# A change to a kernel

A Trainium2 kernel in raw Bass. Each change is traced through the code before it is run; then its result is given, and at the end why.

## The inputs

From the reference program:

~~~python
kernel_name = 'mk_adj_resnorm_d1_adj_r2_10e70f'
_drawn_inputs = setup_inputs
def setup_inputs(seed: int=0):
    np.random.seed(seed)
    _w = jnp.asarray
    def _rec_inputs():
        import jax
        import jax.numpy as jnp
        _gk = jax.random.key(seed)
        x = 7.22e-05 + 1 * jax.random.normal(jax.random.fold_in(_gk, 1), (64, 128, 256), jnp.float32)
        _a = jax.random.bernoulli(jax.random.fold_in(_gk, 2), 0.125, (128, 128))
        _a = jnp.logical_or(_a, jnp.swapaxes(_a, -1, -2))
        _a = jnp.logical_or(_a, jnp.eye(128, dtype=bool))
        _af = _a.astype(jnp.float32)
        _af = _af * jax.random.uniform(jax.random.fold_in(_gk, 3), (128, 128), jnp.float32, 0.05, 0.00390622)
        adj = _af
        return (x, adj)
    x, adj = _rec_inputs()
    def _L0_gnn_setup():
        import jax, jax.numpy as jnp
        import numpy as np
        B, N, D, T = (64, 128, 256, 3)
        def _lin(v, W, b):
            return jnp.einsum('...i,oi->...o', v, W) + b
        key = jax.random.key(seed)
        ks = jax.random.split(key, 12)
        s2 = 1.0 / np.sqrt(2 * D)
        s1 = 1.0 / np.sqrt(D)
        return {'x': jax.random.normal(ks[0], (B, N, D), jnp.float32), 'in_mat': jax.random.uniform(ks[1], (N, N), jnp.float32) / N, 'out_mat': jax.random.uniform(ks[2], (N, N), jnp.float32) / N, 'w3_w': jax.random.normal(ks[3], (D, 2 * D), jnp.float32) * s2, 'w3_b': jnp.zeros((D,), jnp.float32), 'u3_w': jax.random.normal(ks[4], (D, D), jnp.float32) * s1, 'u3_b': jnp.zeros((D,), jnp.float32), 'w4_w': jax.random.normal(ks[5], (D, 2 * D), jnp.float32) * s2, 'w4_b': jnp.zeros((D,), jnp.float32), 'w5_w': jax.random.normal(ks[6], (D, 2 * D), jnp.float32) * s2, 'w5_b': jnp.zeros((D,), jnp.float32), 'u5_w': jax.random.normal(ks[7], (D, D), jnp.float32) * s1, 'u5_b': jnp.zeros((D,), jnp.float32)}
    _L0_gnn_all = _L0_gnn_setup()
    _L0_gnn_in = {k: v for k, v in _L0_gnn_all.items() if k in ('w3_w', 'w3_b', 'u3_w', 'u3_b', 'w4_w', 'w4_b', 'w5_w', 'w5_b', 'u5_w', 'u5_b')}
    del _L0_gnn_all
    return {'x': x, 'adj': adj, 'L0_gnn_w3_w': _L0_gnn_in['w3_w'], 'L0_gnn_w3_b': _L0_gnn_in['w3_b'], 'L0_gnn_u3_w': _L0_gnn_in['u3_w'], 'L0_gnn_u3_b': _L0_gnn_in['u3_b'], 'L0_gnn_w4_w': _L0_gnn_in['w4_w'], 'L0_gnn_w4_b': _L0_gnn_in['w4_b'], 'L0_gnn_w5_w': _L0_gnn_in['w5_w'], 'L0_gnn_w5_b': _L0_gnn_in['w5_b'], 'L0_gnn_u5_w': _L0_gnn_in['u5_w'], 'L0_gnn_u5_b': _L0_gnn_in['u5_b']}
def setup_inputs(seed=0):
    import zlib
    import numpy as np
    out = dict(_drawn_inputs(seed))
    spreads = {'L0_gnn_w3_b': (0.0, 0.442),
     'L0_gnn_u3_b': (0.0, 0.387),
     'L0_gnn_w4_b': (0.0, 0.8),
     'L0_gnn_w5_b': (0.0, 0.1),
     'L0_gnn_u5_b': (0.0, 0.1)}
    factors = {'L0_gnn_w4_w': 3.296}
    for name, (base, spread) in spreads.items():
        noise = np.random.default_rng([zlib.crc32(name.encode()), seed]).standard_normal(out[name].shape)
        drawn = base * np.exp(spread * noise) if base else spread * noise
        out[name] = jnp.asarray(drawn.astype(out[name].dtype))
    for name, factor in factors.items():
        out[name] = (out[name] * factor).astype(out[name].dtype)
    return out
~~~

## The kernel

This version passes the check below. Parts that the changes do not touch are left out, as marked.

~~~python
from contextlib import ExitStack
import concourse.bass as bass
from concourse import mybir
F32 = mybir.dt.float32
F32R = mybir.dt.float32r
ALU = mybir.AluOpType
ACT = mybir.ActivationFunctionType
STEPS = 3
SLOTS = 4
P = 128
EPS = 1e-5
def build(nc, x_rows, x_nodes, x_cols, adj_t, w3_t, w4_t, w5_t, u3_t, u5_t, biases, out_rows):
    N, B, D = out_rows.shape
    ROWS = 512
    GB = ROWS // N
    C = D // P
    HB = GB // 2
    HALF = ROWS // 2
    FR = STEPS * SLOTS
    ROUNDS = B // (GB * SLOTS)
    BLK = 32
    QUADS = P // BLK
    LINE = C * GB * BLK
    WIDE = QUADS * LINE
    DMA = 16
    assert N == P and C == 2 and GB == 4 and ROUNDS * GB * SLOTS == B
    turned_h = [nc.dram_tensor(f"turned_h{k}", [P, QUADS, LINE], F32).ap() for k in range(2)]
    turned_a = nc.dram_tensor("turned_a", [P, QUADS, LINE], F32).ap()
    ctx = ExitStack()
    with ctx:
# ... lines 31 to 34 left out
        def sem(name):
            return ctx.enter_context(nc.semaphore(name))
        ident = sb("ident", [P, P])
        neg_half = sb("neg_half", [P, GB])
        wide = [sb(f"wide{k}", [P, 2, C, D]) for k in range(3)]
        square = [sb(f"square{k}", [P, C, D]) for k in range(2)]
        wsum = [sb(f"wsum{k}", [P, C, D]) for k in range(3)]
        table_probe = sb("table_probe", [P, GB])
        bias_in = sb("bias_in", [P, 5, C])
        bias = sb("bias", [P, 3, C])
        wt_hi = [sb(f"wt_hi{k}", [P, C, D], F32R) for k in range(5)]
        wt_lo = [sb(f"wt_lo{k}", [P, C, D], F32R) for k in range(5)]
        adjT = sb("adjT", [P, N])
        W3, W4, W5, U3, U5 = range(5)
        BZ, BR, BV = range(3)
        xT = [sb(f"xT{q}", [P, C, ROWS]) for q in range(SLOTS)]
        hT = [sb(f"hT{q}", [P, C, ROWS]) for q in range(SLOTS)]
        hn = [sb(f"hn{q}", [P, QUADS, C, GB, BLK]) for q in range(SLOTS)]
        stats = [sb(f"stats{q}", [P, GB, 6]) for q in range(SLOTS)]
        meanvar = [sb(f"meanvar{q}", [P, GB, 2]) for q in range(SLOTS)]
        var_eps = [sb(f"var_eps{q}", [P, GB]) for q in range(SLOTS)]
        neg_mean = [sb(f"neg_mean{q}", [P, GB]) for q in range(SLOTS)]
        rstd = [sb(f"rstd{q}", [P, GB]) for q in range(SLOTS)]
        shift = [sb(f"shift{q}", [P, GB]) for q in range(SLOTS)]
        x_in = [sb(f"x_in{k}", [P, QUADS, C, GB, BLK]) for k in range(2)]
        hb = [sb(f"hb{k}", [P, QUADS, LINE]) for k in range(2)]
        ab = sb("ab", [P, QUADS, LINE])
        aT = sb("aT", [P, QUADS, LINE])
        z = [sb(f"z{k}", [P, C, ROWS]) for k in range(2)]
        y = [sb(f"y{k}", [P, GB, D]) for k in range(2)]
        x_first = y
        y_tail = sb("y_tail", [P, GB, D])
        adjT_hi = sb("adjT_hi", [P, N], F32R)
        adjT_lo = sb("adjT_lo", [P, N], F32R)
# ... lines 69 to 72 left out
        aT_hi = sb("aT_hi", [P, C, ROWS], F32R)
        aT_lo = sb("aT_lo", [P, C, ROWS], F32R)
# ... lines 75 to 79 left out
        ps_v, ps_a = ps("ps_v"), ps("ps_a")
        ps_g = [ps(f"ps_g{k}") for k in range(2)]
        def f32(t):
            return t.bitcast(F32)
        def half(t, h):
            return t[:, :, h * HALF:(h + 1) * HALF]
# ... lines 86 to 89 left out
        def by_block(t):
            return t[:, :, :].rearrange("p q (x i) -> p q x i", i=BLK)
        def quads_first(t):
            return t[:, :, :].rearrange("p c (b q s) -> p q (c b) s", q=QUADS, s=BLK)
        def by_batch(bank):
            return bank.rearrange("p (b d) -> p b d", b=HB)
        w_loaded = [sem(f"w_loaded{k}") for k in range(5)]
        adjT_loaded, bias_loaded = sem("adjT_loaded"), sem("bias_loaded")
        ident_zero, ident_ready, neg_half_ready = sem("ident_zero"), sem("ident_ready"), sem("neg_half_ready")
# ... lines 99 to 105 stand in the diff
        xh_ready = [sem(f"xh_ready{q}") for q in range(SLOTS)]
        moved = [sem(f"moved{q}") for q in range(SLOTS)]
        stats_ready = [sem(f"stats_ready{q}") for q in range(SLOTS)]
        meanvar_ready = [sem(f"meanvar_ready{q}") for q in range(SLOTS)]
        var_eps_ready = [sem(f"var_eps_ready{q}") for q in range(SLOTS)]
        neg_mean_ready = [sem(f"neg_mean_ready{q}") for q in range(SLOTS)]
        rstd_ready = [sem(f"rstd_ready{q}") for q in range(SLOTS)]
        shift_ready = [sem(f"shift_ready{q}") for q in range(SLOTS)]
        normed = [sem(f"normed{q}") for q in range(SLOTS)]
        hb_ready = sem("hb_ready")
        hb_parked = [sem(f"hb_parked{k}") for k in range(2)]
        rows_second = sem("rows_second")
# ... lines 118 to 131 left out
        rh_hi_ready = sem("rh_hi_ready")
        rh_lo_ready = sem("rh_lo_ready")
        vpre_ready = sem("vpre_ready")
        v_ready = sem("v_ready")
        d_ready = sem("d_ready")
        zd_ready = sem("zd_ready")
        h_ready = sem("h_ready")
# ... lines 139 to 144 stand in the diff
            return FR * i + (j + 1)
        def moves(i, j):
            return QUADS * DMA * (STEPS * i + j // SLOTS + 1)
        def parks(i, j):
            return DMA * (FR // 2 * i + j // 2 + 1)
        def turn(i, q):
            return SLOTS // 2 * i + (q // 2 + 1)
        def split_aggregates(i, j):
            return FR * i + (j - 1)
        def rows_loads(i, q):
            return DMA * (turn(i, q) - 1)
        def after(i, j, n):
            return (i, j + n) if j + n < FR else (i + 1, j + n - FR)
        def xT_loads(i, q):
            return DMA * (i if q == 0 else i + 1)
# ... lines 160 to 163 left out
        def h_of(j):
            return xT[j] if j < SLOTS else hT[j % SLOTS]
        PREPARED = (U3, W4, W5, W3, U5)
        SUMMED = {W4: 1, W5: 2, W3: 4}
        def weight(k):
            return square[k - U3] if k in (U3, U5) else wsum[k]
        def y_bank(q, b):
            if q == SLOTS - 2:
                return by_batch(ps_a[:, b // HB, :])[:, b % HB, :]
            if b < HB:
                return ps_g[0][:, b, 0:D]
            return ps_v[:, b - HB, 0:D]
        block = ctx.enter_context(nc.Block())
# ... lines 177 to 187 stand in the diff
                sp.wait_ge(hn_lo_ready, split_aggregates(oi, oq))
                load_rows(i, q)
            def park_h(i, j):
                sp.wait_ge(hb_ready, frames(i, j))
                sp.dma_start(turned_h[j % 2], hb[j % 2][:, :, :]).then_inc(hb_parked[j % 2], DMA)
            def move_h(i, j):
                sp.wait_ge(hb_parked[j % 2], parks(i, j))
                for n in range(QUADS):
                    sp.dma_start(hn[j % SLOTS][n * BLK:(n + 1) * BLK, :, :, :, :].rearrange("r f c b i -> r f (c b i)"),
                                 turned_h[j % 2][:, n, :].rearrange("(f r) x -> r f x", f=QUADS))\
                      .then_inc(moved[j % SLOTS], DMA)
            def park_a(i, j):
                sp.wait_ge(ab_ready, split_aggregates(i, j))
                sp.dma_start(turned_a, ab[:, :, :]).then_inc(ab_parked, DMA)
            def move_a(i, j, first=False):
                sp.wait_ge(ab_parked, DMA * split_aggregates(i, j))
                if not first:
                    sp.wait_ge(a_lo_ready, 2 * frames(*frame_before(i, j)))
                for f in range(QUADS):
                    sp.dma_start(aT[f * BLK:(f + 1) * BLK, :, :],
                                 turned_a[:, f, :].rearrange("(n r) x -> r n x", n=QUADS)).then_inc(a_moved, DMA)
            def store(i, q):
                sp.wait_ge(normed[q], GB * (i + 1))
                sp.dma_start(out_rows[:, bass.ds((SLOTS * i + q) * GB, GB), :],
                             y[q % 2][:, :, :]).then_inc(stored[q % 2], DMA)
# ... lines 213 to 227 left out
                if (carry or j > 0) and refill and bj >= FR - SLOTS:
                    load_cols(bi + 1, bj % SLOTS)
                if refill and j in (4, 5):
                    reload_rows(i + 1, j - 4)
            for k in range(2):
                sp.sem_inc(stored[k], DMA)
            wide_in = [w3_t, w4_t, w5_t]
# ... lines 235 to 250 stand in the diff
            load_cols(0, 2)
            load_rows(0, 3)
            load_cols(0, 3)
            park_a(0, 2)
            move_a(0, 2, first=True)
            EARLY = SLOTS
            for j in range(1, EARLY):
                frame(0, j, False, False)
            with sp.Fori(1, ROUNDS) as i:
                for j in range(EARLY, FR):
                    frame(i - 1, j, True, True)
                for j in range(EARLY):
                    frame(i, j, True, True)
            last = ROUNDS - 1
            for j in range(EARLY, FR - 1):
# ... lines 266 to 279 stand in the diff
                nc.tensor.matmul(dst, lhs_lo, rhs_hi, start=first, stop=False, skip_group_check=True)
                nc.tensor.matmul(dst, lhs_hi, rhs_lo, start=False, stop=False, skip_group_check=True)
                return nc.tensor.matmul(dst, lhs_hi, rhs_hi, start=False, stop=last, skip_group_check=True)
            def dense(dst, k, oc, hi, lo, start, stop):
                for kc in range(C):
                    cols = slice(oc * P, (oc + 1) * P)
                    done = product(dst[:, oc, :], wt_hi[k][:, kc, cols], wt_lo[k][:, kc, cols],
# ... lines 287 to 297 stand in the diff
                        for c in range(C):
                            done = nc.tensor.matmul(bank[:, c, bb * N:(bb + 1) * N],
                                                    x_first[j][:, b, c * P:(c + 1) * P],
                                                    adjT[:, :], start=True, stop=True)
                    done.then_inc(a_ready, 1)
            def aggregate(i, j, first=False):
                pe.wait_ge(hn_hi_ready, split_aggregates(i, j))
# ... lines 305 to 310 left out
                for k in range(2):
                    cols = slice(k * ROWS, (k + 1) * ROWS)
                    product(ps_a[:, k, :], adjT_hi[:, :], adjT_lo[:, :], hn_hi[:, cols], hn_lo[:, cols],
                            True, True).then_inc(a_ready, 1)
            def u_product(i, j):
                pe.wait_ge(hT_hi_ready, C * frames(i, j))
                pe.wait_ge(hT_lo_ready, C * frames(i, j))
                for oc in range(C):
                    dense(ps_g[j % 2], U3, oc, hT_hi, hT_lo, True, False)
# ... lines 320 to 323 left out
            def gate_r(i, j):
                pe.wait_ge(a_hi_ready, 2 * frames(i, j))
                pe.wait_ge(a_lo_ready, 2 * frames(i, j))
                for oc in range(C):
                    dense(ps_g[j % 2], W4, oc, aT_hi, aT_lo, False, True).then_inc(rpre_ready, 1)
            def gate_z(i, j):
                for oc in range(C):
                    pe.wait_ge(r_ready, C * frames(i, j) - 1 + oc)
                    dense(ps_g[j % 2], W3, oc, aT_hi, aT_lo, False, True).then_inc(zpre_ready, 1)
            def value(i, j, carry):
                for oc in range(C):
                    if carry or j > 0:
                        pe.wait_ge(d_ready, C * frames(*frame_before(i, j)) - 1 + oc)
                    dense(ps_v, W5, oc, aT_hi, aT_lo, True, False)
# ... lines 338 to 342 left out
            def candidate(i, j):
                pe.wait_ge(rh_hi_ready, C * frames(i, j))
                pe.wait_ge(rh_lo_ready, C * frames(i, j))
                for oc in range(C):
                    dense(ps_v, U5, oc, rh_hi, rh_lo, False, True).then_inc(vpre_ready, 1)
# ... lines 348 to 350 left out
            def part(dst, w, k, oc, kc, state, start, stop):
                return nc.tensor.matmul(dst[:, oc, :], w[k][:, kc, oc * P:(oc + 1) * P], state[:, kc, :],
                                        start=start, stop=stop, skip_group_check=True)
            def first_u():
                pe.wait_ge(wt_hi_ready, PREPARED.index(U3) + 1)
                for kc in range(C):
                    pe.wait_ge(hT_hi_ready, kc + 1)
                    for oc in range(C):
                        part(ps_g[0], wt_hi, U3, oc, kc, hT_hi, kc == 0, False)
                    pe.wait_ge(wt_lo_ready, PREPARED.index(U3) + 1)
                    for oc in range(C):
                        part(ps_g[0], wt_lo, U3, oc, kc, hT_hi, False, False)
                for kc in range(C):
                    pe.wait_ge(hT_lo_ready, kc + 1)
                    for oc in range(C):
                        part(ps_g[0], wt_hi, U3, oc, kc, hT_lo, False, False)
            def first_dense(dst, k, start, stop, done):
                pe.wait_ge(wt_hi_ready, PREPARED.index(k) + 1)
                pe.wait_ge(a_hi_ready, 2)
                for kc in range(C):
                    for oc in range(C):
                        part(dst, wt_hi, k, oc, kc, aT_hi, start and kc == 0, False)
                pe.wait_ge(a_lo_ready, 2)
                for kc in range(C):
                    for oc in range(C):
                        part(dst, wt_hi, k, oc, kc, aT_lo, False, False)
                pe.wait_ge(wt_lo_ready, PREPARED.index(k) + 1)
                for oc in range(C):
                    for kc in range(C):
                        end = part(dst, wt_lo, k, oc, kc, aT_hi, False, stop and kc == C - 1)
                    if done:
                        end.then_inc(done, 1)
            def keep_warm(n):
                for _ in range(n):
# ... lines 385 to 391 stand in the diff
                first_dense(ps_g[0], W4, False, True, rpre_ready)
                first_dense(ps_v, W5, True, False, None)
                pe.wait_ge(r_ready, C)
                first_dense(ps_g[0], W3, False, True, zpre_ready)
                first_aggregate(1)
                update_product(0, 1, False)
                weight_ready(U5)
# ... lines 399 to 409 left out
            with nc.Fori(1, ROUNDS, engines=(pe.engine,), hint_back_edge=True) as i:
# ... lines 411 to 421 left out
            last = ROUNDS - 1
            candidate(last, FR - 2)
            update_product(last, FR - 1, True)
            gate_r(last, FR - 1)
            def output(q, c, dst):
                for b in range(GB):
                    done = nc.tensor.transpose(by_batch(dst[:, b // HB, :])[:, b % HB, c * P:(c + 1) * P],
# ... lines 429 to 441 stand in the diff
                                               hT[SLOTS - 1][:, c, b * N:(b + 1) * N], ident[:, :])
                if c == C - 1:
                    done.then_inc(y_transposed, 1)
            def last_part(source, c, start):
                for b in range(HB, GB):
                    done = nc.tensor.matmul(y_bank(SLOTS - 1, b)[:, c * P:(c + 1) * P],
                                            source[:, c, b * N:(b + 1) * N], ident[:, :],
                                            start=start and c == 0, stop=not start and c == C - 1,
                                            skip_group_check=True)
                if c == C - 1 and not start:
                    done.then_inc(y_transposed, 1)
            pe.wait_ge(a_lo_ready, 2 * frames(last, FR - 1))
            for c in range(C):
                pe.wait_ge(h_ready, C * frames(last, FR - 2) - 1 + c)
                output(SLOTS - 2, c, ps_a)
# ... lines 457 to 467 stand in the diff
                last_output(c)
# ... lines 469 to 478 stand in the diff
            def first_a_high(j, hf):
                act.wait_ge(a_ready, 2 * frames(0, j) - 1 + hf)
                nc.scalar.copy(half(aT_hi, hf), by_chunk(ps_a[:, hf, :])).then_inc(a_hi_ready, 1)
            def a_high(i, j):
                act.wait_ge(a_moved, QUADS * DMA * split_aggregates(i, j))
                nc.scalar.copy(quads_first(aT_hi), by_block(aT)).then_inc(a_hi_ready, 2)
            def hn_high(i, j):
# ... lines 486 to 488 left out
                else:
                    act.wait_ge(moved[j % SLOTS], moves(i, j - SLOTS))
                    src = hn[j % SLOTS]
                nc.scalar.copy(hn_hi[:, :], flat(src[:, :, :, :, :])).then_inc(hn_hi_ready, 1)
            def h_high(i, j, c, first=False):
                if first:
                    act.wait_ge(xT_first[c], DMA)
                elif j < SLOTS:
                    act.wait_ge(xT_loaded[j], xT_loads(i, j))
# ... lines 498 to 500 left out
            def tanh_v(i, j):
                for oc in range(C):
                    act.wait_ge(vpre_ready, C * frames(i, j) - 1 + oc)
                    nc.scalar.activation(ps_v[:, oc, :], ps_v[:, oc, :], ACT.Tanh,
                                         bias=bias[:, BV, oc:oc + 1]).then_inc(v_ready, 1)
            def normalise(i, q):
                act.wait_ge(shift_ready[q], i + 1)
                act.wait_ge(stored[q % 2], DMA * turn(i, q))
                for b in range(GB):
                    nc.scalar.activation(y[q % 2][:, b, :].rearrange("p (c f i) -> p f c i", c=C, f=QUADS),
                                         hn[q][:, :, :, b, :], ACT.Identity, bias=shift[q][:, b:b + 1],
                                         scale=rstd[q][:, b:b + 1]).then_inc(normed[q], 1)
            def frame(i, j, carry, following, second, first=False):
                if carry or j > 0:
                    tanh_v(*frame_before(i, j))
                for oc in range(C):
# ... lines 517 to 519 left out
                    nc.scalar.activation(r_sb[:, oc, :], ps_g[j % 2][:, oc, :], ACT.Sigmoid,
                                         bias=bias[:, BR, oc:oc + 1]).then_inc(r_ready, 1)
                    if first and oc == 0:
                        weight_high(W3)
# ... lines 524 to 531 left out
                for oc in range(C):
# ... lines 533 to 535 left out
                    nc.scalar.activation(z[j % 2][:, oc, :], ps_g[j % 2][:, oc, :], ACT.Sigmoid,
                                         bias=bias[:, BZ, oc:oc + 1]).then_inc(z_ready, 1)
                if first:
                    weight_high(U5)
                    act.wait_ge(adjT_loaded, DMA)
# ... lines 541 to 546 left out
                if j == FR - 1:
                    normalise(i, 0)
                elif carry and j < SLOTS - 1:
                    normalise(i - 1, j + 1)
            def weight_high(k):
                if k in SUMMED:
                    act.wait_ge(wsum_ready, SUMMED[k])
# ... lines 554 to 560 stand in the diff
            for c in range(C):
                h_high(0, 0, c, first=True)
            for hf in range(2):
                first_a_high(0, hf)
            weight_high(W4)
            weight_high(W5)
            act.wait_ge(bias_ready, 3)
# ... lines 568 to 570 left out
            with act.Fori(1, ROUNDS) as i:
# ... lines 572 to 575 left out
            last = ROUNDS - 1
            frame(last, FR - 2, True, (last, FR - 1), None)
            j = FR - 1
            def scale(q, b):
                act.wait_ge(shift_ready[q], ROUNDS)
                if b == 0:
                    act.wait_ge(stored[q % 2], DMA * turn(last, q))
                if q == SLOTS - 2:
                    nc.scalar.activation(y[q % 2][:, b, :], y_bank(q, b), ACT.Identity, bias=shift[q][:, b:b + 1],
                                         scale=rstd[q][:, b:b + 1]).then_inc(normed[q], 1)
                else:
                    nc.scalar.activation(y[q % 2][:, b, :].rearrange("p (c f i) -> p f c i", c=C, f=QUADS),
                                         hn[q][:, :, :, b, :], ACT.Identity, bias=shift[q][:, b:b + 1],
                                         scale=rstd[q][:, b:b + 1]).then_inc(normed[q], 1)
            def last_tanh(frame_of, oc):
                act.wait_ge(vpre_ready, C * frames(last, frame_of) - 1 + oc)
                nc.scalar.activation(ps_v[:, oc, :], ps_v[:, oc, :], ACT.Tanh,
                                     bias=bias[:, BV, oc:oc + 1]).then_inc(v_ready, 1)
            tanh_v(last, j - 1)
            for oc in range(C):
                scale(0, oc)
                act.wait_ge(rpre_ready, C * frames(last, j) - 1 + oc)
                nc.scalar.activation(r_sb[:, oc, :], ps_g[1][:, oc, :], ACT.Sigmoid,
                                     bias=bias[:, BR, oc:oc + 1]).then_inc(r_ready, 1)
            scale(0, 2)
            for oc in range(C):
# ... lines 602 to 631 stand in the diff
                dve.wait_ge(moved[q], moves(i, FR - SLOTS + q))
                for b in range(GB):
                    nc.vector.bn_stats(stats[q][:, b, :], hn[q][:, :, :, b, :]).then_inc(stats_ready[q], 1)
                dve.wait_ge(stats_ready[q], GB * (i + 1))
                dve.sem_inc(dve_passed, 1)
                for b in range(GB):
                    nc.vector.bn_aggr(meanvar[q][:, b, :], stats[q][:, b, :]).then_inc(meanvar_ready[q], 1)
            def transpose_blocks(i, j, again):
                dve.wait_ge(h_ready, C * frames(i, j))
                if again:
                    bi, bj = (i, j - 2) if j >= 2 else (i - 1, j - 2 + FR)
                    dve.wait_ge(moved[bj % SLOTS], moves(bi, bj))
                nc.vector.transpose(by_block(hb[j % 2]), quads_first(hT[j % SLOTS])).then_inc(hb_ready, 1)
            def transpose_a(i, j, first=False):
                dve.wait_ge(a_ready, 2 * frames(i, j))
                if not first:
                    dve.wait_ge(a_moved, QUADS * DMA * split_aggregates(*frame_before(i, j)))
                nc.vector.transpose(ab[:, :, :].rearrange("p q x -> p (q x)"),
                                    ps_a[:, :, :].rearrange("p k x -> p (k x)")).then_inc(ab_ready, 1)
            def first_a_low(j, hf):
                dve.wait_ge(a_hi_ready, 2 * frames(0, j) - 1 + hf)
                nc.vector.tensor_tensor(half(aT_lo, hf), by_chunk(ps_a[:, hf, :]), f32(half(aT_hi, hf)),
                                        ALU.subtract).then_inc(a_lo_ready, 1)
            def a_low(i, j):
                dve.wait_ge(a_hi_ready, 2 * frames(i, j))
                nc.vector.tensor_tensor(quads_first(aT_lo), by_block(aT), f32(quads_first(aT_hi)),
                                        ALU.subtract).then_inc(a_lo_ready, 2)
            def hn_low(i, j):
                dve.wait_ge(hn_hi_ready, split_aggregates(i, j))
                src = x_in[j % 2] if j < SLOTS else hn[j % SLOTS]
                nc.vector.tensor_tensor(hn_lo[:, :], flat(src[:, :, :, :, :]), f32(hn_hi[:, :]),
                                        ALU.subtract).then_inc(hn_lo_ready, 1)
            def add_x(i, j):
                q = j % SLOTS
                dve.wait_ge(h_ready, C * frames(i, j))
                nc.vector.tensor_tensor(xT[q][:, :, :], xT[q][:, :, :], hT[q][:, :, :],
                                        ALU.add).then_inc(xh_ready[q], 1)
            def v_minus_h(i, j, c):
                dve.wait_ge(v_ready, C * frames(i, j) - 1 + c)
                nc.vector.tensor_tensor(dz[:, c, :], ps_v[:, c, :], h_of(j)[:, c, :],
                                        ALU.subtract).then_inc(d_ready, 1)
            def times_z(i, j, c):
                dve.wait_ge(d_ready, C * frames(i, j) - 1 + c)
                nc.vector.tensor_tensor(dz[:, c, :], dz[:, c, :], z[j % 2][:, c, :],
                                        ALU.mult).then_inc(zd_ready, 1)
            def new_h(i, j, c):
                dve.wait_ge(zd_ready, C * frames(i, j) - 1 + c)
                base = h_of(j)
                if j >= FR - SLOTS:
                    base = xT[j % SLOTS]
# ... lines 682 to 684 left out
            def times_r(i, j, c):
                dve.wait_ge(r_ready, C * frames(i, j) - 1 + c)
                nc.vector.tensor_tensor(rh[:, c, :], r_sb[:, c, :], h_of(j)[:, c, :],
                                        ALU.mult).then_inc(rh_ready, 1)
            def rh_low(i, j, c):
                dve.wait_ge(rh_hi_ready, C * frames(i, j) - 1 + c)
                nc.vector.tensor_tensor(rh_lo[:, c, :], rh[:, c, :], f32(rh_hi[:, c, :]),
                                        ALU.subtract).then_inc(rh_lo_ready, 1)
            def h_low(i, j, c):
                dve.wait_ge(hT_hi_ready, C * frames(i, j) - 1 + c)
                nc.vector.tensor_tensor(hT_lo[:, c, :], h_of(j)[:, c, :], f32(hT_hi[:, c, :]),
                                        ALU.subtract).then_inc(hT_lo_ready, 1)
            def frame(i, j, carry, following, second, first=False, final=False):
# ... lines 698 to 706 left out
                for c in range(C):
                    times_r(i, j, c)
                    if first and c == 0:
                        weight_low(W3)
# ... lines 711 to 722 left out
                if first:
# ... lines 724 to 727 left out
                    nc.vector.tensor_tensor(adjT_lo[:, :], adjT[:, :], f32(adjT_hi[:, :]),
                                            ALU.subtract).then_inc(adj_lo_ready, 1)
# ... lines 730 to 748 left out
            def sum_halves(k):
                dve.wait_ge(w_loaded[k], DMA)
                nc.vector.tensor_tensor(wsum[k][:, :, :], wide[k][:, 0, :, :], wide[k][:, 1, :, :],
                                        ALU.add).then_inc(wsum_ready, 1)
            def subtract_r():
                dve.wait_ge(wsum_ready, SUMMED[W3] - 1)
                nc.vector.tensor_tensor(wsum[W3][:, :, :], wsum[W3][:, :, :], wsum[W4][:, :, :],
                                        ALU.subtract).then_inc(wsum_ready, 1)
            def weight_low(k):
                dve.wait_ge(wt_hi_ready, PREPARED.index(k) + 1)
                nc.vector.tensor_tensor(wt_lo[k][:, :, :], weight(k)[:, :, :], f32(wt_hi[k][:, :, :]),
                                        ALU.subtract).then_inc(wt_lo_ready, 1)
            weight_low(U3)
# ... lines 762 to 767 left out
            dve.wait_ge(bias_loaded, DMA)
            for b, (l, r) in ((BZ, (0, 1)), (BR, (2, 1)), (BV, (3, 4))):
                nc.vector.tensor_tensor(bias[:, b, :], bias_in[:, l, :], bias_in[:, r, :],
                                        ALU.add).then_inc(bias_ready, 1)
            sum_halves(W5)
            sum_halves(W3)
# ... lines 774 to 778 left out
            with dve.Fori(1, ROUNDS) as i:
# ... lines 780 to 783 left out
            last = ROUNDS - 1
# ... lines 785 to 792 left out
            def row_stats(q, b):
                nc.vector.bn_stats(stats[q][:, b, :], hn[q][:, :, :, b, :]).then_inc(stats_ready[q], 1)
            def last_aggr(q, batches):
                for b in batches:
                    nc.vector.bn_aggr(meanvar[q][:, b, :], stats[q][:, b, :]).then_inc(meanvar_ready[q], 1)
            def bank_stats(q, hf):
                dve.wait_ge(y_transposed, 2 * (q - (SLOTS - 2)) + hf + 1)
                for b in range(hf * HB, (hf + 1) * HB):
                    nc.vector.bn_stats(stats[q][:, b, :], y_bank(q, b)).then_inc(stats_ready[q], 1)
# ... lines 802 to 818 stand in the diff
                bank_aggr(SLOTS - 2, hf)
            def minus_h(c, rows, done):
                dve.wait_ge(v_ready, C * frames(last, j) - 1 + c)
                nc.vector.tensor_tensor(dz[:, c, rows], ps_v[:, c, rows], hT[SLOTS - 1][:, c, rows],
# ... lines 823 to 846 stand in the diff
            for hf in range(2):
                part = slice(hf * HB, (hf + 1) * HB)
                bank_stats(q, hf)
                bank_aggr(q, hf)
                dve.wait_ge(meanvar_ready[q], GB * last + HB * (hf + 1))
                nc.vector.tensor_scalar(var_eps[q][:, part], meanvar[q][:, part, 1], EPS, None,
                                        ALU.add).then_inc(var_eps_ready[q], 1)
            for b in (1, 3):
                dve.wait_ge(rstd_ready[q], last + 1 + b // HB)
                nc.vector.tensor_scalar(y_tail[:, b, :], y_bank(q, b), meanvar[q][:, b, 0:1], rstd[q][:, b:b + 1],
                                        ALU.subtract, ALU.mult).then_inc(tail_normed[b], 1)
        @block.gpsimd
        def _(pool):
            def scale_and_shift(i, q, part=slice(0, GB), nth=1, in_loop=True):
                pool.wait_ge(meanvar_ready[q], GB * i + part.stop)
                if in_loop:
                    pool.sem_inc(pool_passed, 1)
                nc.gpsimd.tensor_scalar(var_eps[q][:, part], meanvar[q][:, part, 1], EPS, None,
                                        ALU.add).then_inc(var_eps_ready[q], 1)
                nc.gpsimd.tensor_scalar(neg_mean[q][:, part], meanvar[q][:, part, 0], -1.0, None,
                                        ALU.mult).then_inc(neg_mean_ready[q], 1)
                pool.wait_ge(var_eps_ready[q], i + nth)
                nc.gpsimd.tensor_tensor(rstd[q][:, part], var_eps[q][:, part], neg_half[:, part],
                                        ALU.pow).then_inc(rstd_ready[q], 1)
                pool.wait_ge(rstd_ready[q], i + nth)
                pool.wait_ge(neg_mean_ready[q], i + nth)
                nc.gpsimd.tensor_tensor(shift[q][:, part], neg_mean[q][:, part], rstd[q][:, part],
                                        ALU.mult).then_inc(shift_ready[q], 1)
# ... lines 875 to 879 left out
            pool.wait_ge(neg_half_ready, 1)
            with pool.Fori(1, ROUNDS) as i:
                for q in range(SLOTS):
                    scale_and_shift(i - 1, q)
            last = ROUNDS - 1
            for q in (0, 1, 2):
                scale_and_shift(last, q, in_loop=False)
# ... lines 887 to 901 stand in the diff
    from concourse.bass_utils import run_bass_kernel_spmd
    x, adj = np.asarray(inputs["x"]), np.asarray(inputs["adj"])
    B, N, D = x.shape
    C, GB, QUADS, BLK = D // P, 4, 4, 32
    def w(name):
        return np.asarray(inputs[f"L0_gnn_{name}_w"])
    def features_first(a, parts):
# ... lines 909 to 917 stand in the diff
        "w5_t": features_first(w("w5"), 2),
        "u3_t": features_first(w("u3"), 1)[:, 0],
        "u5_t": features_first(w("u5"), 1)[:, 0],
        "biases": np.stack([np.asarray(inputs[f"L0_gnn_{k}_b"]).reshape(C, P) for k in bias_names]).transpose(2, 0, 1),
    }
    nc = bacc.Bacc("TRN2", target_bir_lowering=False, num_devices=1)
    arrays, args = {}, []
# ... lines 925 to 928 left out
    args.append(nc.dram_tensor("out", (N, B, D), F32, kind="ExternalOutput").ap())
# ... lines 930 to 932 left out
~~~

## The check

Each version is built for the chip and then run in the instruction-level simulator with its race detector on. The run must end, and the outputs must be finite and agree with the reference within bounds. A version can fail by a data race, a semaphore race, a deadlock, NaN or inf, wrong values, a read of memory that it has not written, or a refusal by the build. The simulator fills memory that was never written with NaN and refuses most reads of bytes that still belong to an earlier tile.

## Change 1, to the kernel above

~~~diff
--- before.py
+++ after.py
@@ -99,7 +99,7 @@
         wsum_ready, bias_ready = sem("wsum_ready"), sem("bias_ready")
         wt_hi_ready, wt_lo_ready = sem("wt_hi_ready"), sem("wt_lo_ready")
         x_loaded = [sem(f"x_loaded{k}") for k in range(2)]
-        rows_first = [sem(f"rows_first{hf}") for hf in range(2)]
+        rows_first = sem("rows_first")
         stored = [sem(f"stored{k}") for k in range(2)]
         xT_loaded = [sem(f"xT_loaded{q}") for q in range(SLOTS)]
         xT_first = [sem(f"xT_first{c}") for c in range(C)]
@@ -139,6 +139,7 @@
         tail_zpre, tail_z, tail_zd, tail_h = sem("tail_zpre"), sem("tail_z"), sem("tail_zd"), sem("tail_h")
         tail_d = sem("tail_d")
         tail_normed = [sem(f"tail_normed{b}") for b in range(GB)]
+        tail_centred = [sem(f"tail_centred{hf}") for hf in range(2)]
         tail_stored = sem("tail_stored")
         pool_passed, dve_passed = sem("pool_passed"), sem("dve_passed")
         def frames(i, j):
@@ -177,11 +178,11 @@
         @block.sync
         def _(sp):
             def load_cols(i, q):
-                sp.dma_start(xT[q][:, :, :], x_cols[:, bass.ds(SLOTS * i + q, 1), :, :]
-                             .rearrange("p g c r -> p (g c) r")).then_inc(xT_loaded[q], DMA)
+                sp.dma_start(xT[q][:, :, :], x_cols[bass.ds(SLOTS * i + q, 1), :, :, :]
+                             .rearrange("g p c r -> p (g c) r")).then_inc(xT_loaded[q], DMA)
             def load_rows(i, q):
                 sp.dma_start(flat(x_in[q % 2][:, :, :, :, :]),
-                             x_rows[:, bass.ds(SLOTS * i + q, 1), :].rearrange("p g x -> p (g x)"))\
+                             x_rows[bass.ds(SLOTS * i + q, 1), :, :].rearrange("g p x -> p (g x)"))\
                   .then_inc(x_loaded[q % 2], DMA)
             def reload_rows(i, q):
                 oi, oq = (i, q - 2) if q >= 2 else (i - 1, q + 2)
@@ -235,16 +236,14 @@
             def load_wide(k):
                 sp.dma_start(wide[k][:, :, :, :], wide_in[k]).then_inc(w_loaded[k], DMA)
             sp.dma_start(adjT[:, :], adj_t).then_inc(adjT_loaded, DMA)
-            for hf in range(2):
-                part = slice(hf * HB, (hf + 1) * HB)
-                sp.dma_start(x_first[0][:, part, :], x_nodes[:, part, :]).then_inc(rows_first[hf], DMA)
+            sp.dma_start(square[0][:, :, :], u3_t).then_inc(w_loaded[U3], DMA)
             for c in range(C):
-                sp.dma_start(xT[0][:, c, :], x_cols[:, 0, c, :]).then_inc(xT_first[c], DMA)
+                sp.dma_start(xT[0][:, c, :], x_cols[0, :, c, :]).then_inc(xT_first[c], DMA)
             load_wide(W4)
             sp.dma_start(bias_in[:, :, :], biases).then_inc(bias_loaded, DMA)
             load_wide(W5)
             load_wide(W3)
-            sp.dma_start(x_first[1][:, :, :], x_nodes[:, GB:2 * GB, :]).then_inc(rows_second, DMA)
+            sp.dma_start(x_first[1][:, :, :], x_nodes[1]).then_inc(rows_second, DMA)
             load_cols(0, 1)
             sp.dma_start(square[1][:, :, :], u5_t).then_inc(w_loaded[U5], DMA)
             load_rows(0, 2)
@@ -266,14 +265,14 @@
                 frame(last, j, True, False, second=j + 2 < FR)
             for q in (0, 1, 2):
                 store(last, q)
-            for b in range(HB):
-                sp.wait_ge(tail_normed[b], 1)
-            sp.dma_start(out_rows[:, B - GB:B - GB + HB, :], y_tail[:, 0:HB, :]).then_inc(tail_stored, DMA)
-            sp.wait_ge(tail_normed[GB - 1], 1)
-            sp.dma_start(out_rows[:, B - 1:B, :], y_tail[:, GB - 1:GB, :]).then_inc(tail_stored, DMA)
+            for hf in range(2):
+                for b in range(hf * HB, (hf + 1) * HB):
+                    sp.wait_ge(tail_normed[b], 1)
+                sp.dma_start(out_rows[:, B - GB + hf * HB:B - GB + (hf + 1) * HB, :],
+                             y_tail[:, hf * HB:(hf + 1) * HB, :]).then_inc(tail_stored, DMA)
             sp.wait_ge(stored[0], DMA * (SLOTS // 2 * ROUNDS + 1))
             sp.wait_ge(stored[1], DMA * (SLOTS // 2 * ROUNDS))
-            sp.wait_ge(tail_stored, DMA * 3)
+            sp.wait_ge(tail_stored, DMA * 2)
         @block.tensor
         def _(pe):
             def product(dst, lhs_hi, lhs_lo, rhs_hi, rhs_lo, first, last):
@@ -287,11 +286,8 @@
                                    hi[:, kc, :], lo[:, kc, :], start and kc == 0, stop and kc == C - 1)
                 return done
             def first_aggregate(j):
-                if j == 1:
-                    pe.wait_ge(rows_second, DMA)
+                pe.wait_ge(rows_second if j == 1 else rows_first, DMA)
                 for hf in range(2):
-                    if j == 0:
-                        pe.wait_ge(rows_first[hf], DMA)
                     bank = by_chunk(ps_a[:, hf, :])
                     for bb in range(HB):
                         b = hf * HB + bb
@@ -385,7 +381,7 @@
                     nc.tensor.transpose(ps_g[0][:, 0, 0:P], ident[:, :], ident[:, :])
             def first_round():
                 pe.wait_ge(ident_ready, 1)
-                keep_warm(20)
+                keep_warm(14)
                 pe.wait_ge(adjT_loaded, DMA)
                 first_aggregate(0)
                 first_u()
@@ -429,13 +425,6 @@
                                                hT[q][:, c, b * N:(b + 1) * N], ident[:, :])
                     if c == C - 1 and b % HB == HB - 1:
                         done.then_inc(y_transposed, 1)
-            def last_gate_z(oc, hf):
-                rows = slice(hf * HALF, (hf + 1) * HALF)
-                for kc in range(C):
-                    cols = slice(oc * P, (oc + 1) * P)
-                    done = product(ps_g[1][:, oc, rows], wt_hi[W3][:, kc, cols], wt_lo[W3][:, kc, cols],
-                                   aT_hi[:, kc, rows], aT_lo[:, kc, rows], False, kc == C - 1)
-                done.then_inc(tail_zpre, 1)
             def last_output(c):
                 for b in range(HB):
                     done = nc.tensor.transpose(y_bank(SLOTS - 1, b)[:, c * P:(c + 1) * P],
@@ -457,11 +446,8 @@
             value(last, FR - 1, True)
             candidate(last, FR - 1)
             pe.wait_ge(r_ready, C * frames(last, FR - 1))
-            for hf in range(2):
-                for oc in range(C):
-                    if hf == 1:
-                        pe.wait_ge(tail_z, oc + 1)
-                    last_gate_z(oc, hf)
+            for oc in range(C):
+                dense(ps_g[1], W3, oc, aT_hi, aT_lo, False, True).then_inc(tail_zpre, 1)
             pe.wait_ge(z_ready, C * frames(last, FR - 2))
             for c in range(C):
                 pe.wait_ge(tail_h, c + 1)
@@ -469,10 +455,9 @@
                 if c == 0:
                     pe.wait_ge(d_ready, C * frames(last, FR - 1))
                     pe.wait_ge(xh_ready[SLOTS - 1], last + 1)
-                    for k in range(C):
-                        last_part(xT[SLOTS - 1], k, True)
+                last_part(xT[SLOTS - 1], c, True)
             for c in range(C):
-                pe.wait_ge(tail_zd, C + c + 1)
+                pe.wait_ge(tail_zd, C * c + 2)
                 last_part(dz, c, False)
         @block.scalar
         def _(act):
@@ -554,7 +539,7 @@
                 else:
                     act.wait_ge(w_loaded[k], DMA)
                 nc.scalar.copy(wt_hi[k][:, :, :], weight(k)[:, :, :]).then_inc(wt_hi_ready, 1)
-            act.dma_start(square[0][:, :, :], u3_t).then_inc(w_loaded[U3], DMA)
+            act.dma_start(x_first[0][:, :, :], x_nodes[0]).then_inc(rows_first, DMA)
             act.wait_ge(neg_half_ready, 1)
             nc.scalar.activation(table_probe[:, :], neg_half[:, :], ACT.Sigmoid)
             weight_high(U3)
@@ -602,30 +587,32 @@
                 act.wait_ge(rh_ready, C * frames(last, j) - 1 + oc)
                 nc.scalar.copy(rh_hi[:, oc, :], rh[:, oc, :]).then_inc(rh_hi_ready, 1)
             scale(0, 3)
+            for b in range(GB):
+                scale(1, b)
             last_tanh(j, 0)
-            scale(1, 0)
             last_tanh(j, 1)
-            for hf in range(2):
-                for oc in range(C):
+            for oc in range(C):
+                act.wait_ge(tail_zpre, oc + 1)
+                for hf in range(2):
                     rows = slice(hf * HALF, (hf + 1) * HALF)
-                    act.wait_ge(tail_zpre, C * hf + oc + 1)
                     nc.scalar.activation(z[1][:, oc, rows], ps_g[1][:, oc, rows], ACT.Sigmoid,
                                          bias=bias[:, BZ, oc:oc + 1]).then_inc(tail_z, 1)
             for b in range(1, GB):
-                scale(1, b)
-            scale(2, 0)
-            scale(2, 1)
+                scale(2, b)
             q = SLOTS - 1
-            def last_scale(b):
-                act.wait_ge(shift_ready[q], last + 1 + b // HB)
-                nc.scalar.activation(y_tail[:, b, :], y_bank(q, b), ACT.Identity, bias=shift[q][:, b:b + 1],
+            def centre(b):
+                act.wait_ge(neg_mean_ready[q], last + 1 + b // HB)
+                nc.scalar.activation(y_tail[:, b, :], y_bank(q, b), ACT.Identity,
+                                     bias=neg_mean[q][:, b:b + 1]).then_inc(tail_centred[b // HB], 1)
+            def scale_centred(b):
+                act.wait_ge(rstd_ready[q], last + 1 + b // HB)
+                act.wait_ge(tail_centred[b // HB], 1)
+                nc.scalar.activation(y_tail[:, b, :], y_tail[:, b, :], ACT.Identity,
                                      scale=rstd[q][:, b:b + 1]).then_inc(tail_normed[b], 1)
-            scale(2, 2)
-            last_scale(0)
-            scale(2, 3)
-            last_scale(2)
-            act.wait_ge(tail_normed[2], 1)
-            act.dma_start(out_rows[:, B - 2:B - 1, :], y_tail[:, 2:3, :]).then_inc(tail_stored, DMA)
+            centre(0)
+            scale_centred(0)
+            centre(2)
+            scale_centred(2)
         @block.vector
         def _(dve):
             def statistics(i, q):
@@ -802,17 +789,16 @@
             def bank_aggr(q, hf):
                 dve.wait_ge(stats_ready[q], GB * last + HB * (hf + 1))
                 last_aggr(q, range(hf * HB, (hf + 1) * HB))
+            dve.wait_ge(moved[1], moves(last, FR - SLOTS + 1))
+            for b in range(GB - 1):
+                row_stats(1, b)
             times_r(last, j, 0)
-            dve.wait_ge(moved[1], moves(last, FR - SLOTS + 1))
-            row_stats(1, 0)
-            row_stats(1, 1)
+            row_stats(1, GB - 1)
+            dve.wait_ge(stats_ready[1], GB * ROUNDS)
+            last_aggr(1, range(GB))
             times_r(last, j, 1)
             rh_low(last, j, 0)
             rh_low(last, j, 1)
-            row_stats(1, 2)
-            row_stats(1, 3)
-            dve.wait_ge(stats_ready[1], GB * ROUNDS)
-            last_aggr(1, range(GB))
             for hf in range(2):
                 bank_stats(SLOTS - 2, hf)
             for hf in range(2):
@@ -823,24 +809,29 @@
                                         ALU.subtract).then_inc(done, 1)
             def last_times_z(c, hf):
                 rows = slice(hf * HALF, (hf + 1) * HALF)
-                dve.wait_ge(tail_z, C * hf + c + 1)
+                dve.wait_ge(tail_z, C * c + hf + 1)
                 nc.vector.tensor_tensor(dz[:, c, rows], dz[:, c, rows], z[1][:, c, rows], ALU.mult).then_inc(tail_zd, 1)
             def add_base(c):
                 rows = slice(0, HALF)
-                dve.wait_ge(tail_zd, c + 1)
+                dve.wait_ge(tail_zd, C * c + 1)
                 dve.wait_ge(xh_ready[SLOTS - 1], last + 1)
                 nc.vector.tensor_tensor(hT[SLOTS - 1][:, c, rows], dz[:, c, rows], xT[SLOTS - 1][:, c, rows],
                                         ALU.add).then_inc(tail_h, 1)
             minus_h(0, slice(0, ROWS), d_ready)
+            q = SLOTS - 2
+            dve.wait_ge(rstd_ready[q], ROUNDS)
+            dve.wait_ge(stored[0], DMA * turn(last, q))
+            nc.vector.tensor_scalar(y[0][:, 0, :], y_bank(q, 0), meanvar[q][:, 0, 0:1], rstd[q][:, 0:1],
+                                    ALU.subtract, ALU.mult).then_inc(normed[q], 1)
             minus_h(1, slice(0, HALF), tail_d)
             dve.wait_ge(d_ready, C * frames(last, j) - 1)
             last_times_z(0, 0)
             minus_h(1, slice(HALF, ROWS), d_ready)
+            last_times_z(0, 1)
             add_base(0)
             dve.wait_ge(tail_d, 1)
             last_times_z(1, 0)
             add_base(1)
-            last_times_z(0, 1)
             dve.wait_ge(d_ready, C * frames(last, j))
             last_times_z(1, 1)
             q = SLOTS - 1
@@ -887,15 +878,12 @@
             q = SLOTS - 1
             for hf in range(2):
                 part = slice(hf * HB, (hf + 1) * HB)
+                pool.wait_ge(meanvar_ready[q], GB * last + HB * (hf + 1))
+                nc.gpsimd.tensor_scalar(neg_mean[q][:, part], meanvar[q][:, part, 0], -1.0, None,
+                                        ALU.mult).then_inc(neg_mean_ready[q], 1)
                 pool.wait_ge(var_eps_ready[q], last + hf + 1)
                 nc.gpsimd.tensor_tensor(rstd[q][:, part], var_eps[q][:, part], neg_half[:, part],
                                         ALU.pow).then_inc(rstd_ready[q], 1)
-                nc.gpsimd.tensor_scalar(neg_mean[q][:, part], meanvar[q][:, part, 0], -1.0, None,
-                                        ALU.mult).then_inc(neg_mean_ready[q], 1)
-                pool.wait_ge(rstd_ready[q], last + hf + 1)
-                pool.wait_ge(neg_mean_ready[q], last + hf + 1)
-                nc.gpsimd.tensor_tensor(shift[q][:, part], neg_mean[q][:, part], rstd[q][:, part],
-                                        ALU.mult).then_inc(shift_ready[q], 1)
 def kernel(**inputs):
     import numpy as np
     import concourse.bacc as bacc
@@ -909,9 +897,9 @@
         return a.T.reshape(parts, C, P, D).transpose(2, 0, 1, 3)
     bias_names = ("w3", "u3", "w4", "w5", "u5")
     laid = {
-        "x_rows": x.reshape(B // GB, GB, N, C, QUADS, BLK).transpose(2, 0, 4, 3, 1, 5).reshape(N, B // GB, GB * D),
-        "x_nodes": x[0:2 * GB].transpose(1, 0, 2),
-        "x_cols": x.reshape(B // GB, GB * N, C, P).transpose(3, 0, 2, 1),
+        "x_rows": x.reshape(B // GB, GB, N, C, QUADS, BLK).transpose(0, 2, 4, 3, 1, 5).reshape(B // GB, N, GB * D),
+        "x_nodes": x[0:2 * GB].reshape(2, GB, N, D).transpose(0, 2, 1, 3),
+        "x_cols": x.reshape(B // GB, GB * N, C, P).transpose(0, 3, 2, 1),
         "adj_t": adj.T,
         "w3_t": features_first(w("w3"), 2),
         "w4_t": features_first(w("w4"), 2),
~~~

### Trace

1. Hunks in order.
- `rows_first` becomes one semaphore.
- `tail_centred` is added, two semaphores.
- `load_cols` and `load_rows` index the group dimension first.
- SP loads `u3_t` into `square[0]`, and the `x_first[0]` load moves to ACT.
- The tail stores become two halves, with `tail_stored` 2.
- `first_aggregate` waits once, and the warm-up is 14.
- `last_gate_z` is replaced by `dense` into `ps_g[1]`.
- `last_part` on `xT` is split over `c`, with new `tail_zd` thresholds.
- ACT tail: `scale(1, b)` comes before the tanh, the sigmoid order changes, `scale(2, 0)` is removed, and `centre` and `scale_centred` are new.
- DVE tail: slot 1 statistics move earlier, a `tensor_scalar` writes `y[0][:, 0, :]`, and the `times_z` order changes.
- Pool tail: `shift` of slot 3 is dropped and `neg_mean` comes first.
- The host layouts change.

2. Layouts. `x_rows` is now transposed (0,2,4,3,1,5): group, node, quad, C, GB, BLK, giving (16, 128, 1024). The slice `[ds, :, :]` gives (1,128,1024), and "g p x -> p (g x)" gives (128,1024), the same bytes per partition as before. `x_cols` is (group, P, C, rows), and `x_cols[0, :, c, :]` is [128,512]. `x_nodes` is (2,N,GB,D), and `x_nodes[0]` is [128,4,256], matching `x_first`. These agree.

3. Start-up. `rows_first` gets 16 from ACT's DMA, and PE waits `rows_second if j == 1 else rows_first` for 16. `w_loaded[U3]` gets 16 from SP, and `weight_high(U3)` waits on it. Each buffer has its writer before its first reader.

4. Tail sigmoids. `dense(ps_g[1], W3, oc, ...)` increments `tail_zpre` to 1, then 2. ACT waits `oc + 1` and issues hf 0 and 1, so `tail_z` after (oc,hf) is 2*oc+hf+1. DVE waits `C * c + hf + 1`, the same number. The DVE order is (0,0), (0,1), (1,0), (1,1), so `tail_zd` reads 1, 2, 3, 4. `add_base` waits 1 and 3. PE waits 2 and 4. Every threshold names the right product.

5. Do the accumulation groups in `ps_v` survive the split? For b=2 and 3 the banks are `ps_v[:, 0, :]` and `ps_v[:, 1, :]`. The first matmul, c=0, has start and clears its bank's bits. The c=1 `xT` part writes columns 128:256 with bits clear and overwrites. `dz` then adds to both. DVE's reads of `ps_v` are covered by `pe.wait_ge(d_ready, C * frames(last, FR - 1))` at c=0. The `last_output` transposes go to `ps_g[0]`, a different tensor.

6. Slot 3 normalisation. Pool's `neg_mean_ready[3]` stands at 3 after the loop and goes to 4 and 5. `centre` waits `last + 1 + b // HB`, which is 4 and 5. `rstd_ready` runs likewise. `scale_centred` waits `tail_centred[b // HB]` at 1, written by centre(0) and centre(2), so the in-place read-after-write is guarded. ACT reads batches 0 and 2, and DVE reads 1 and 3. Their banks are `ps_g[0][:,0]` and `ps_v[:,0]` against `ps_g[0][:,1]` and `ps_v[:,1]`, all distinct. SP waits for all four `tail_normed` and for 32 on `tail_stored`, which two DMAs supply.

7. Can the moved slot 1 work deadlock? `scale(1, b)` waits `shift_ready[1]` at 4. Pool supplies it from `meanvar_ready[1]`, which `last_aggr(1, range(GB))` raises. That aggregate now sits before `times_r(last, j, 1)` and behind `times_r(last, j, 0)`, and needs `moved[1]` and, through the latter, `r_ready`. ACT has issued both `rh_hi` copies before `scale(1, b)`, and `times_r` itself waits only for `r_ready`. No cycle shows. The SP lines placing move (last, 9) are left out.

8. The new DVE instruction writes `y[0][:, 0, :]` for slot 2. It waits `rstd_ready[2]` at ROUNDS=4 and `stored[0]` at 16*turn(3,2)=16*8=128. `stored[0]` starts at 16 from `sp.sem_inc`. Stores of slots 0 and 2 in rounds 0 to 2 bring it to 112, and store (3,0) to 128. So 128 means that the store of slot 0, which reads all of `y[0]`, has landed. DVE's own write is safe. `normed[2]` gets one from DVE and three from ACT, and SP waits for the full 16.

9. What about ACT's writes of `y[0][:, 1..3, :]`? The loop is now `for b in range(1, GB): scale(2, b)`. Inside `scale`, the wait is `if b == 0: act.wait_ge(stored[q % 2], DMA * turn(last, q))`. The removed `scale(2, 0)` was the only ACT call that made it for slot 2. With b starting at 1, ACT waits only `shift_ready[2]`.

10. Does another chain bring `stored[0]` ≥ 128 to ACT?
- `scale(0, 0)` waits 16*7=112, before the last slot 0 store.
- `scale(1, 0)` waits on `stored[1]`.
- `shift_ready[2]` comes from Pool, which waits `meanvar_ready[2]`. DVE raises that in `bank_aggr(SLOTS - 2, hf)`, ahead of its `stored[0]` wait.
- `tail_zpre` comes from PE after `candidate` and `r_ready`. `vpre_ready` comes from the same products. Both depend on `rh` and `aT`, not on stores.
- DVE work after its wait (`minus_h(1, ...)`, `times_z`) feeds `tail_zd` and `tail_h`, and ACT waits on neither before `scale(2, 1)`.

The DMA of store (3,0), issued once `normed[0]` is 16, reads `y[0]` batches 0 to 3. ACT writes batches 1 to 3 of the same buffer with nothing ordering the two.

11. A second place on the same line. DVE reads `y_bank(2, 0)`, which is `ps_a[:, 0, :]` batch 0. ACT's `scale(2, 1)` reads `ps_a[:, 0, :]` batch 1, the same bank and quadrants. The Trainium skill's PSUM page counts two engines reading one bank and quadrant at once as a collision. No semaphore runs from that DVE read to ACT or back. DVE could be held by `stored[0]` while ACT proceeds.

12. Weighing. Layouts, counts and the slot 3 path close. The lost `stored[0]` wait leaves an unordered write against a DMA read of `y[0]` on every schedule, even if the clock usually puts the store first. The bank pair in `ps_a` is unordered as well. Values would probably stay right, so the race detector should speak first. The forecast is a data race on `y[0]` in the last round.

Verdict before the run: it fails with a data race (chance of passing: 8 in 100).

### Result

The version failed with a data race.

~~~text
PsumBankConflict: PSUM bank conflict (core 0): Activation READ(ps_a) and the earlier DVE READ(ps_a) both use PSUM bank 2, partitions 0-31, and nothing orders them: the earlier instruction is DVE instruction #909 and engine Activation is only synchronized with DVE instructions through #907.
Prior Instruction I-4611 : DVE TensorScalarPtr wait:S[stored0]>=128 out=[dt.float32@y0_set:[[1024, 128], [1, 256]]] in=[dt.float32@ps_a_set:[[1024, 128], [1, 256]], dt.float32@meanvar2_set:[[8, 128], [1, 1]], dt.float32@rstd2_set:[[4, 128], [1, 1]]] op0=AluOpType.subtract reverse0=False op1=AluOpType.mult reverse1=False apply_transpose=False is_tensor_scalar_addr=False is_scalar_tensor_tensor=False is_tensor_tensor_scan=False negate_second_output=False  update:S[normed2]++1
Current Instruction I-3519 : ACT Activation wait:S[shift_ready2]>=4 out=[dt.float32@y0_set+256:[[1024, 128], [1, 256]]] in=[dt.float32@ps_a_set+256:[[1024, 128], [1, 256]], dt.float32@shift2_set+1:[[4, 128], [1, 1]], dt.float32@rstd2_set+1:[[4, 128], [1, 1]], 0] func=ActivationFunctionType.Identity  update:S[normed2]++1
~~~

## Trying a fix

Step 11 found this pair: DVE #909 reads `ps_a` batch 0, Activation reads batch 1 in bank 2, synchronized only through #907. Steps 9 and 10 add the lost `stored0` order. ACT must wait for DVE's `normed2` increment, 13; that increment follows `stored0` at 128, so one wait orders both.

~~~diff
--- before.py
+++ after.py
@@ -598,4 +598,5 @@
                     nc.scalar.activation(z[1][:, oc, rows], ps_g[1][:, oc, rows], ACT.Sigmoid,
                                          bias=bias[:, BZ, oc:oc + 1]).then_inc(tail_z, 1)
+            act.wait_ge(normed[SLOTS - 2], GB * last + 1)
             for b in range(1, GB):
                 scale(2, b)
~~~

ACT has raised `normed[2]` to 12 in earlier rounds, so 13 needs DVE's increment, which follows both its bank read and the `stored[0]` wait. ACT's three later increments are ordered after the wait. DVE reaches that instruction from `minus_h(0, ...)`, whose tanh ACT has already issued, and store (3,0) needs only `scale(0, 3)`, so no cycle shows. The risk left is a second fault in the reordered tail or in left-out SP lines. Chance of passing: 86 in 100.

The patched version passed the check.

By the code, one wait orders both the `ps_a` reads and the `y[0]` writes, and the pass agrees with that; the patched version was not run on a chip. The patch cures the fault, and ACT gives up overlapping batches 1 to 3 with DVE's batch 0. "ACT must wait" is too strong: DVE could wait for ACT's reads, with ACT's `stored[0]` wait restored. "needs only `scale(0, 3)`" is false: `store` needs `normed[0]` at 16, and SP's earlier frames, partly left out.

## Why change 1 failed

The deciding rule is on the Trainium skill's PSUM page: two engines that access one bank and quadrant at the same time collide, reads against reads included, and disjoint columns do not help. Before the change ACT read all four batches of slot 2 itself, in its own queue, and `scale(2, 0)` made the `stored[0]` wait. A chip would be harmed whenever the two reads overlap; whether they do here was not run.

The trace in hindsight. The forecast of a data race was right. Step 11 decided it.

Step 12 is false in "The forecast is a data race on `y[0]`": the message names `ps_a`, bank 2. Its "Values would probably stay right" does not hold for a chip on which the two reads overlap: colliding reads mostly return wrong data.

Step 10 is false in "`vpre_ready` comes from the same products". `vpre_ready` comes from the U5 products in `candidate`, `tail_zpre` from W3 in `dense`; the conclusion there stands.

Recounted and correct: `turn(3,2)` is 8, so 128; `stored[0]` is 112 before the last slot 0 store.

No run reported the `y[0]` write against the store, but the printed lines show that it was unordered. The patched version orders it too. Step 7 left the move of slot 1 open because its lines are left out; the patched version passes with that move in place.

To carry over. When part of a loop's work moves to another engine, check which PSUM bank and quadrants it shares with the work left behind, reads included, and check which waits vanish with the removed call, such as one guarded by `if b == 0`.
